# A change to a kernel

A Trainium2 kernel in raw Bass. Each change is traced through the code before it is run; then its result is given, and at the end why.

## The inputs

From the reference program:

~~~python
kernel_name = 'mk_hybrid_d1_jaxref_r8_73b810'
~~~

The reference program's inputs, by name, type and shape:

~~~text
L0_attn_a_x: float32 [8, 512, 128]
L0_attn_a_in_proj_w: float32 [4, 384, 128]
L0_attn_a_in_proj_b: float32 [4, 384]
L0_attn_a_out_proj_w: float32 [4, 128, 128]
L0_attn_a_out_proj_b: float32 [4, 128]
L0_attn_a_ffn1_w: float32 [4, 512, 128]
L0_attn_a_ffn1_b: float32 [4, 512]
L0_attn_a_ffn2_w: float32 [4, 128, 512]
L0_attn_a_ffn2_b: float32 [4, 128]
L0_attn_a_ln1_w: float32 [4, 128]
L0_attn_a_ln1_b: float32 [4, 128]
L0_attn_a_ln2_w: float32 [4, 128]
L0_attn_a_ln2_b: float32 [4, 128]
L0_attn_a_final_w: float32 [128]
L0_attn_a_final_b: float32 [128]
L0_attn_b_W_q: float32 [128, 128]
L0_attn_b_W_k: float32 [128, 128]
L0_attn_b_W_v: float32 [128, 128]
L0_attn_b_W_o: float32 [128, 128]
L0_ffn_centroids: float32 [8, 128]
L0_ffn_Wp: float32 [128, 128]
L0_ffn_bp: float32 [128]
L0_ffn_W1: float32 [8, 128, 512]
L0_ffn_b1: float32 [8, 512]
L0_ffn_W2: float32 [8, 512, 128]
L0_ffn_b2: float32 [8, 128]
~~~

## The kernel

This version passes the check below. Parts that the changes do not touch are left out, as marked.

~~~python
import math
from contextlib import ExitStack
import numpy as np
import concourse.bass as bass
from concourse import mybir
F32 = mybir.dt.float32
BF16 = mybir.dt.bfloat16
ALU = mybir.AluOpType
ACT = mybir.ActivationFunctionType
AX = mybir.AxisListType
P = 128
D = 128
T = 512
TT = T // P
JOBS = 8
H, HD = 16, 8
LAYERS = 4
FT = 4
E = 8
EPS = 1e-5
NEG = -3.0e38
NPART = 3
ROW_ALIBI = NPART * NPART * HD
N_ALIBI = 12
ROW_MAX = 96
ROWS = ROW_MAX + NPART
LOADS = NPART + NPART * NPART
PAIRS = H // 2
QUADS = H // 4
CPP = 5
CHUNKS = PAIRS * CPP
CPQ = 2 * CPP
HCOLS = 1280
SKEW = 2 * CPP
AP_QKV, AP_WO, AP_BV, AP_BO, AP_COL, AP_N = 0, 384, 512, 640, 768, 772
FP_W1, FP_W2, FP_B2, FP_COL, FP_N = 0, 512, 1024, 1152, 1158
BP_N = 6 * D
MP_C, MP_WP, MP_BP, MP_B1, MP_N = 0, 8, 136, 137, 137 + 32
def _plain(eng):
    eng.get_value_cache().nocache = True
def hybrid_kernel(nc, x, apack, fpack, final, bpack, mpack, b2e, w1e, w2e,
                  alibi, rope, out, part_scr):
    ctx = ExitStack()
    with ctx:
        def sb(name, shape, dt=F32):
            return ctx.enter_context(nc.sbuf_tensor(name, shape, dt))
        def sem(name):
            return ctx.enter_context(nc.semaphore(name))
# ... lines 49 to 52 left out
        mask_b = sb("mask_b", [P, P], BF16)
        half = sb("half", [P, TT])
        mhalf = sb("mhalf", [P, TT])
        ones = sb("ones", [P, P])
# ... lines 57 to 76 left out
        QS = [sb(f"QS{i}", [P, H, T], BF16) for i in range(2)]
        KS = [sb(f"KS{i}", [P, H, T], BF16) for i in range(2)]
        V = [sb(f"V{i}", [P, TT, H, HD + 1]) for i in range(3)]
        big = sb("big", [P, 12288])
        Pq = [big[:, n * 4 * HCOLS:(n + 1) * 4 * HCOLS].rearrange("p (h c) -> p h c", h=4) for n in range(2)]
        W1 = big[:, 0:4096].rearrange("p (e f) -> p e f", e=E)
        W2 = big[:, 4096:8192].rearrange("p (e f d) -> p e f d", e=E, f=FT)
        hT = [big[:, 8192 + 2048 * n:8192 + 2048 * (n + 1)].rearrange("p (f t) -> p f t", f=FT) for n in range(2)]
        mx = sb("mx", [P, H, 10])
        mneg = sb("mneg", [P, TT, H])
        mres = sb("mres", [P, TT, H])
        mparts = sb("mparts", [P, TT, P], BF16)
        mT = sb("mT", [NPART * H, T], BF16)
        spare = sb("spare", [P, 1])
        OT = sb("OT", [P, QUADS, T])
        rl = sb("rl", [P, H])
        attn = sb("attn", [P, TT, D])
        attnT = sb("attnT", [P, T])
        xload = resid[:].rearrange("p k (t d) -> p k t d", t=TT)
        xpT, sqT = qk[:, 0, :], qk[:, 1, :]
        cproj = sb("cproj", [P, E])
        cn = sb("cn", [P, 3, E])
        R = sb("R", [P, TT, E + 1])
# ... lines 100 to 105 left out
        bank = [ctx.enter_context(nc.psum_tensor(f"bank{i}", [P, T], F32)) for i in range(8)]
# ... lines 107 to 109 left out
        bankH, bankY = bank[0:4], bank[4:6]
        const_done = sem("const_done")
        const_zero = sem("const_zero")
        pv_clear = sem("pv_clear")
        load_const = sem("load_const")
        alibi_loaded = sem("alibi_loaded")
        alibi_cleared = sem("alibi_cleared")
        x_loaded = sem("x_loaded")
        xr_loaded = [sem(f"xr_loaded{n}") for n in range(2)]
        apack_loaded = sem("apack_loaded")
        fpack_loaded = sem("fpack_loaded")
        mw_loaded = sem("mw_loaded")
        bqs_ready = sem("bqs_ready")
        ln_step = sem("ln_step")
        rstd_ready = sem("rstd_ready")
        xn_ready = sem("xn_ready")
        xt_ready = sem("xt_ready")
        xnT_ready = sem("xnT_ready")
        init_step = sem("init_step")
# ... lines 129 to 138 left out
        p3_ready = sem("p3_ready")
        parts_stored = sem("parts_stored")
        stack_loaded = [sem(f"stack_loaded{g}") for g in range(QUADS)]
        a_ready = sem("a_ready")
# ... lines 143 to 157 left out
        o_ready = sem("o_ready")
        x_added = sem("x_added")
        h_ready = sem("h_ready")
        gelu_done = sem("gelu_done")
        y_ready = sem("y_ready")
        f_added = sem("f_added")
        eh_ready = sem("eh_ready")
        egelu_done = sem("egelu_done")
# ... lines 166 to 170 left out
        cproj_pow = sem("cproj_pow")
        cproj_ready = sem("cproj_ready")
        xp_ready = sem("xp_ready")
        xpT_ready = sem("xpT_ready")
# ... lines 175 to 182 left out
        out_ready = sem("out_ready")
# ... lines 184 to 186 left out
            def __init__(self, eng, s, n, each):
                self.eng, self.s, self.base, self.each, self.k = eng, s, n * each, each, 0
            def link(self, ins, wait=True):
                ins.then_inc(self.s, 1)
                self.k += 1
                assert self.k <= self.each
                if wait:
                    self.eng.wait_ge(self.s, self.base + self.k)
            def end(self):
                assert self.k == self.each, (self.k, self.each)
        def tiles(buf, J):
            if isinstance(J, int):
                return buf[:, J * TT:(J + 1) * TT, :]
            return buf[:, bass.ds(J * TT, TT), :]
        def tile1(buf, J, t):
            if isinstance(J, int):
                return buf[:, J * TT + t, :]
            return buf[:, bass.ds(J * TT + t, 1), :].rearrange("p a d -> p (a d)")
        A_CHUNKS = [[(0, 0, 3)], [(0, 0, 2), (0, 384, 0)], [(1, 0, 3)], [(1, 0, 2), (1, 384, 0)],
                    [(0, 0, 1), (1, 256, 1)]]
        B_CHUNKS = [[(0, 0, 0)], [(0, 0, 1), (0, 384, 3)], [(1, 0, 0)], [(1, 0, 1), (1, 384, 3)],
                    [(0, 0, 2), (1, 256, 2)]]
        KT_COL = [0, 512, 1024, 896]
        def iterations(base, job_a, job_b, extras):
            for i in range(-2, JOBS + 1):
                for pos in range(CHUNKS):
                    a_glob = (i + 1) * CHUNKS + pos + SKEW
                    ja, ca = divmod(a_glob, CHUNKS)
                    for what, rel, at in extras:
                        if at == (pos, 0) and 0 <= i + rel < JOBS:
                            what(base, i + rel)
                    if 0 <= ja < JOBS and job_a:
                        job_a(base, ja, ca)
                    if 0 <= i < JOBS and job_b:
                        job_b(base, i, pos)
                    for what, rel, at in extras:
                        if at == (pos, 1) and 0 <= i + rel < JOBS:
                            what(base, i + rel)
        ROPE_EACH = 4
        @block.tensor
        def _(pe):
            mm = nc.tensor.matmul
            def transposes(X, L):
                pe.wait_ge(xn_ready, L + 1)
                for t in range(TT):
                    last = nc.tensor.transpose(bankF[:, t * P:(t + 1) * P], xn[:, t, :], ident[:])
                last.then_inc(xt_ready, 1)
            def attention(base, X0, L0, rope_job):
                w = bp_sb if rope_job else ap_sb
                wq, wk, wv, wo = ([0, 256, 512, 640] if rope_job else [0, 128, 256, AP_WO])
                def xt(b, j):
                    if j >= 1:
                        pe.wait_ge(v_ready, b + j)
                    transposes(X0 + j, L0 + j)
                def project(b, j, k):
                    if k == 0:
                        pe.wait_ge(xnT_ready, X0 + j + 1)
                    else:
                        pe.wait_ge(qk_ready, 2 * (b + j) + 1)
                    mm(bankF[:], ap_sb[:, k * D:(k + 1) * D], xnT[:], start=True, stop=True).then_inc(proj_ready, 1)
                def project_rope(b, j, k):
                    if k == 0:
                        pe.wait_ge(xnT_ready, X0 + j + 1)
                    else:
                        pe.wait_ge(rproj_used, ROPE_EACH * j + k)
                    mm(bankF[:], bp_sb[:, k * D:(k + 1) * D], xnT[:], start=True, stop=True).then_inc(rproj_ready, 1)
                def project_v(b, j):
                    if rope_job:
                        pe.wait_ge(rproj_used, ROPE_EACH * (j + 1))
                        wv = bp_sb[:, 4 * D:5 * D]
                    else:
                        pe.wait_ge(qk_ready, 2 * (b + j) + 2)
                        wv = ap_sb[:, 2 * D:3 * D]
                    for t in range(TT):
                        last = mm(bankF[:, t * D:(t + 1) * D], xnT[:, t * P:(t + 1) * P], wv, start=True, stop=True)
                    last.then_inc(proj_ready, 1)
# ... lines 263 to 288 left out
                def pv(b, j, g):
                    pe.wait_ge(exp_done, CHUNKS * (b + j) + CPQ * (g + 1))
                    if g == 0:
                        pe.wait_ge(v_ready, b + j + 1)
                    if j > 0 or g > 0:
                        pe.wait_ge(ot_done, QUADS * (b + j) + g)
                    for kt in range(TT):
                        for h in range(4):
                            last = mm(bankPV[32 * h:32 * h + HD + 1, kt * P:T], V[j % 3][:, kt, 4 * g + h, :],
                                      Pq[g % 2][:, h, KT_COL[kt]:KT_COL[kt] + T - kt * P],
                                      start=(kt == 0), stop=(kt == TT - 1))
                    last.then_inc(pv_done, 1)
                def ot_transposes(b, j, t):
                    if t == 0:
                        pe.wait_ge(ot_done, QUADS * (b + j + 1))
                        if j + 1 < JOBS:
                            pe.wait_ge(mT_ready, b + j + 2)
                        else:
                            pe.wait_ge(x_added, 2 * (b + j) - 1)
                    else:
                        pe.wait_ge(norm_done, TT * (b + j) + t)
                    for g in range(QUADS):
                        last = nc.tensor.transpose(bankR[:, g * P:(g + 1) * P], OT[:, g, t * P:(t + 1) * P], ident[:])
                    last.then_inc(otT_ready, 1)
                def attn_transposes(b, j):
                    pe.wait_ge(norm_done, TT * (b + j + 1))
                    for t in range(TT):
                        last = nc.tensor.transpose(bankR[:, t * P:(t + 1) * P], attn[:, t, :], ident[:])
                    last.then_inc(attnT_made, 1)
                def out_project(b, j):
                    pe.wait_ge(attnT_ready, b + j + 1)
                    wo = bp_sb[:, 5 * D:6 * D] if rope_job else ap_sb[:, AP_WO:AP_WO + D]
                    for t in range(TT):
                        last = mm(bankR[:, t * D:(t + 1) * D], attnT[:, t * P:(t + 1) * P], wo, start=True, stop=True)
                    last.then_inc(o_ready, 1)
                def max_transposes(b, j):
                    pe.wait_ge(mparts_ready, b + j + 1)
                    if j >= 2:
                        pe.wait_ge(x_added, 2 * (b + j - 2) + 1)
                    elif j == 1:
                        pe.wait_ge(mT_ready, b + 1)
                    for t in range(TT):
                        last = nc.tensor.transpose(mT_ps[:, t * P:(t + 1) * P],
                                                   mparts[:, t, :], ident_b[:])
                    last.then_inc(mT_made, 1)
# ... lines 334 to 345 left out
            def hidden(xT, w1, f, banks_free, ready):
                banks_free()
                for ft in range(FT):
                    last = mm(bankH[ft][:], w1(ft), xT[:], start=True, stop=True).then_inc(ready, 1)
            def ffn(L):
                F0 = L * JOBS
                X0, L0 = 16 * L + JOBS, 16 * L + 2 * JOBS
                def xt(j):
                    if j >= 1:
                        pe.wait_ge(xnT_ready, X0 + j)
                    transposes(X0 + j, L0 + j)
                def up(j):
                    pe.wait_ge(xnT_ready, X0 + j + 1)
                    if j == 0:
                        pe.wait_ge(fpack_loaded, 16 * (L + 1))
                    if j >= 1:
                        pe.wait_ge(gelu_done, FT * (F0 + j))
                    for ft in range(FT):
                        mm(bankH[ft][:], fp_sb[:, FP_W1 + ft * P:FP_W1 + (ft + 1) * P], xnT[:],
                           start=True, stop=True).then_inc(h_ready, 1)
                def down(j):
                    pe.wait_ge(gelu_done, FT * (F0 + j + 1))
                    if j >= 2:
                        pe.wait_ge(f_added, 2 * (F0 + j - 1) - 1)
                    for t in range(TT):
                        for ft in range(FT):
                            last = mm(bankY[j % 2][:, t * D:(t + 1) * D], hT[j % 2][:, ft, t * P:(t + 1) * P],
                                      fp_sb[:, FP_W2 + ft * D:FP_W2 + (ft + 1) * D],
                                      start=(ft == 0), stop=(ft == FT - 1))
                    last.then_inc(y_ready, 1)
                xt(0)
                for j in range(JOBS):
                    up(j)
                    if j + 1 < JOBS:
                        xt(j + 1)
                    if j >= 1:
                        down(j - 1)
                down(JOBS - 1)
            def experts(round_, X0, L0):
                def xt(M):
                    pe.wait_ge(xnT_ready, X0 + M)
                    pe.wait_ge(xn_ready, L0 + M + 1)
                    for t in range(TT):
                        last = nc.tensor.transpose(bankF[:, t * P:(t + 1) * P], xn[:, t, :], ident[:])
                    last.then_inc(xt_ready, 1)
                def up(M, xT, e):
                    EI = M * E + e
                    pe.wait_ge(egelu_done, FT * EI)
                    for ft in range(FT):
                        mm(bankH[ft][:], W1[:, e, ft * P:(ft + 1) * P], xT[:],
                           start=True, stop=True).then_inc(eh_ready, 1)
                def down(M, e, first):
                    EI = M * E + e
                    pe.wait_ge(egelu_done, FT * (EI + 1))
                    if not (first and e < 2):
                        pe.wait_ge(ey_used, EI - 1)
                    for t in range(TT):
                        for ft in range(FT):
                            last = mm(bankY[e % 2][:, t * D:(t + 1) * D], hT[e % 2][:, ft, t * P:(t + 1) * P],
                                      W2[:, e, ft, :], start=(ft == 0), stop=(ft == FT - 1))
                    last.then_inc(ey_ready, 1)
                def route(M, xT):
                    pe.wait_ge(b2_added, M)
                    mm(bankR[:], mp_sb[:, MP_WP:MP_WP + D], xT[:], start=True, stop=True).then_inc(xp_ready, 1)
                def route2(M):
                    pe.wait_ge(xpT_ready, 2 * (M + 1))
                    for t in range(TT):
                        mm(bankR[:, t * 16:t * 16 + E], xpT[:, t * P:(t + 1) * P], cproj[:], start=True, stop=True)
                        last = mm(bankR[:, t * 16 + E:t * 16 + E + 1], sqT[:, t * P:(t + 1) * P], ones[:, 0:1],
                                  start=True, stop=True)
                    last.then_inc(r_ready, 1)
                def bias1(M, p):
                    pe.wait_ge(comb_ready, M + 1)
                    for t in range(TT):
                        last = nc.tensor.transpose(bankR[0:E, t * P:(t + 1) * P], comb[p][:, t, :], ident[:])
                    last.then_inc(combT_made, 1)
                def bias2(M):
                    pe.wait_ge(combT_ready, M + 1)
                    for t in range(TT):
                        last = mm(bankR[:, t * D:(t + 1) * D], combT[:, t * P:(t + 1) * P], b2_sb[:],
                                  start=True, stop=True)
                    last.then_inc(b2_ready, 1)
                if round_ == 0:
                    pe.wait_ge(c_step, 1)
                    pe.wait_ge(xn_ready, L0 + 1)
                    mm(bankR[:, 0:E], ones[:], cn[:, 0, :], start=True, stop=True).then_inc(c_made, 1)
                    pe.wait_ge(cproj_ready, 1)
                pe.wait_ge(mw_loaded, 32 * (round_ + 1))
                M0 = round_ * JOBS
                xt(M0)
                def job(M, p, first, last):
                    xT = [xnT, xnT2][p]
                    pe.wait_ge(xnT_ready, X0 + M + 1)
                    route(M, xT)
                    up(M, xT, 0)
                    route2(M)
                    up(M, xT, 1)
                    down(M, 0, first)
                    up(M, xT, 2)
                    down(M, 1, first)
                    bias1(M, p)
                    up(M, xT, 3)
                    bias2(M)
                    down(M, 2, first)
                    for e in range(4, E):
                        up(M, xT, e)
                        down(M, e - 1, first)
                        if e == 5 and not last:
                            xt(M + 1)
                    down(M, E - 1, first)
# ... lines 456 to 475 left out
        def _(act):
            A = nc.scalar.activation
            def evac_x(X, dst):
                act.wait_ge(xt_ready, X + 1)
                A(dst[:], bankF[:], ACT.Copy).then_inc(xnT_ready, 1)
            def attention(base, X0, rope_job):
                def xnt(b, j):
                    act.wait_ge(xt_ready, X0 + j + 1)
                    if rope_job:
                        A(xnT[:], bankF[:], ACT.Copy).then_inc(xnT_ready, 1)
                    else:
                        A(xnT[:], bankF[:], ACT.Identity, bias=ap_sb[:, AP_COL + 1:AP_COL + 2],
                          scale=ap_sb[:, AP_COL:AP_COL + 1]).then_inc(xnT_ready, 1)
                def evac_qk(b, j, k):
                    act.wait_ge(proj_ready, 3 * (b + j) + k + 1)
                    if k == 0:
                        act.wait_ge(p3_ready, 2 * (b + j))
                    if k == 0:
                        A(qk[:, 0, :], bankF[:], ACT.Identity, bias=bqs[:], scale=1.0 / math.sqrt(HD)).then_inc(qk_ready, 1)
                    else:
                        A(qk[:, 1, :], bankF[:], ACT.Identity,
                          bias=ap_sb[:, AP_COL + 3:AP_COL + 4]).then_inc(qk_ready, 1)
                def exps(b, j, c):
                    pair, k = divmod(c, CPP)
                    g = pair // 2
                    if c % CPQ == 0 and (j > 0 or g >= 2):
                        act.wait_ge(pv_done, QUADS * (b + j) + g - 1)
                    act.wait_ge(b_ready, CHUNKS * (b + j) + c + 1)
                    bk = bankB[(CHUNKS * j + c) % 3]
                    h0 = 2 * (pair % 2)
                    if k < 4:
                        dst = Pq[g % 2][:, h0 + k // 2, (k % 2) * T:(k % 2) * T + T]
                        src = bk[:]
                    else:
                        dst = Pq[g % 2][:, h0:h0 + 2, 2 * T:HCOLS]
                        src = bk[:].rearrange("p (h c) -> p h c", h=2)
                    A(dst, src, ACT.Exp).then_inc(exp_done, 1)
                def evac_ot(b, j, g):
                    act.wait_ge(pv_done, QUADS * (b + j) + g + 1)
                    if g == 0 and j > 0:
                        act.wait_ge(otT_ready, TT * (b + j))
                    A(OT[:, g, :], bankPV[:], ACT.Copy).then_inc(ot_done, 1)
                def evac_attn(b, j):
                    act.wait_ge(attnT_made, b + j + 1)
                    A(attnT[:], bankR[:], ACT.Copy).then_inc(attnT_ready, 1)
                extras = [(xnt, 2, (1, 1))]
                if not rope_job:
                    extras += [(lambda b, j, k=k: evac_qk(b, j, k), 2, (4 + 3 * k, 1)) for k in range(2)]
                extras += [(lambda b, j: evac_ot(b, j, 3), -1, (4, 1))]
                extras += [(lambda b, j, g=g: evac_ot(b, j, g), 0, (10 * g + 14, 1)) for g in range(3)]
                extras += [(evac_attn, -1, (16, 1))]
                iterations(base, None, exps, extras)
# ... lines 528 to 536 left out
                def ffn_x(j):
                    act.wait_ge(xt_ready, X0 + j + 1)
                    if j == 0:
                        act.wait_ge(fpack_loaded, 16 * (L + 1))
                    else:
                        act.wait_ge(h_ready, FT * (F0 + j))
                    A(xnT[:], bankF[:], ACT.Identity, bias=fp_sb[:, FP_COL + 1:FP_COL + 2],
                      scale=fp_sb[:, FP_COL:FP_COL + 1]).then_inc(xnT_ready, 1)
                def ffn_gelu(j):
                    if j >= 2:
                        act.wait_ge(y_ready, F0 + j - 1)
                    for ft in range(FT):
                        act.wait_ge(h_ready, FT * (F0 + j) + ft + 1)
                        A(hT[j % 2][:, ft, :], bankH[ft][:], ACT.Gelu,
                          bias=fp_sb[:, FP_COL + 2 + ft:FP_COL + 3 + ft]).then_inc(gelu_done, 1)
# ... lines 552 to 556 left out
            def experts(round_, X0):
                def job(M, p, first, last):
                    act.wait_ge(xp_ready, M + 1)
                    A(xpT, bankR[:], ACT.Identity, bias=mp_sb[:, MP_BP:MP_BP + 1]).then_inc(xpT_ready, 1)
                    A(sqT, bankR[:], ACT.Square, bias=mp_sb[:, MP_BP:MP_BP + 1]).then_inc(xpT_ready, 1)
                    for e in range(E):
                        EI = M * E + e
                        if not (first and e < 2):
                            act.wait_ge(ey_ready, EI - 1)
                        for ft in range(FT):
                            act.wait_ge(eh_ready, FT * EI + ft + 1)
                            A(hT[e % 2][:, ft, :], bankH[ft][:], ACT.Gelu,
                              bias=mp_sb[:, MP_B1 + e * FT + ft:MP_B1 + e * FT + ft + 1]).then_inc(egelu_done, 1)
                        if e == 2:
                            act.wait_ge(combT_made, M + 1)
                            A(combT[:], bankR[0:E, :], ACT.Copy).then_inc(combT_ready, 1)
                        if e == 5 and not last:
                            evac_x(X0 + M + 1, [xnT2, xnT][p])
                M0 = round_ * JOBS
# ... lines 576 to 588 left out
        def _(dve):
            v = nc.vector
            def ln_stats(n, J, src=None):
                ch = Chain(dve, ln_step, n, 3)
                rows = tiles(xs, J) if src is None else src
                for t in range(TT):
                    row = tile1(xs, J, t) if src is None else src[:, t, :]
                    last = v.bn_stats(stats[:, t, :], row)
                ch.link(last)
                v.tensor_copy(spare[:], half[:, 0:1])
                for t in range(TT):
                    last = v.bn_aggr(mv[:, t, :], stats[:, t, :])
                ch.link(last)
                ch.link(v.tensor_scalar(veps[:], mv[:, :, 1], EPS, None, ALU.add), wait=False)
                ch.end()
            def ln_apply(n, J, src=None, dst=None):
                dve.wait_ge(rstd_ready, n + 1)
                for t in range(TT):
                    row = tile1(xs, J, t) if src is None else src[:, t, :]
                    to = xn[:, t, :] if dst is None else dst[:, t, :]
                    last = v.tensor_scalar(to, row, mv[:, t, 0:1], rstd[:, t:t + 1], ALU.subtract, ALU.mult)
                last.then_inc(xn_ready, 1)
            def attention(base, X0, L0, j0_stream, rope_job):
                def lns(b, j):
                    ln_stats(L0 + j, j)
                def lna(b, j):
                    if j >= 1:
                        dve.wait_ge(xt_ready, X0 + j)
                    ln_apply(L0 + j, j)
                def split1(b, j, k):
                    dve.wait_ge(qk_ready, 2 * (b + j) + k + 1)
                    dve.wait_ge(parts_stored, 96 * (b + j))
                    v.tensor_copy(parts[:, k, 0, :], qk[:, k, :]).then_inc(p1_ready, 1)
                def split2(b, j, k):
                    dve.wait_ge(r1_ready, 2 * (b + j) + k + 1)
                    v.tensor_copy(parts[:, k, 1, :], resid[:, k, :]).then_inc(p2_ready, 1)
                def rotate(b, j, n):
                    k = n // 2
                    dve.wait_ge(rproj_ready, ROPE_EACH * j + n + 1)
                    if n % 2 == 0:
                        if k == 0:
                            dve.wait_ge(p3_ready, 2 * (b + j))
                        v.tensor_tensor(qk[:, k, :], bankF[:], rope_sb[:, 2 * k, :], ALU.mult).then_inc(rproj_used, 1)
                    else:
                        v.tensor_tensor(rtmp[:, k, :], bankF[:], rope_sb[:, 2 * k + 1, :],
                                        ALU.mult).then_inc(rproj_used, 1)
                        dve.wait_ge(rproj_used, ROPE_EACH * j + n + 1)
                        v.tensor_tensor(qk[:, k, :], qk[:, k, :], rtmp[:, k, :], ALU.add).then_inc(qk_ready, 1)
                        split1(b, j, k)
                def take_v(b, j):
                    dve.wait_ge(proj_ready, (96 + j + 1) if rope_job else 3 * (b + j) + 3)
                    dst = V[j % 3][:, :, :, 0:HD]
                    src = bankF[:].rearrange("p (t h d) -> p t h d", t=TT, h=H)
                    if j >= 3:
                        dve.wait_ge(pv_done, QUADS * (b + j - 2))
                    if rope_job:
                        v.tensor_copy(dst, src).then_inc(v_ready, 1)
                    else:
                        bias = ap_sb[:, AP_BV:AP_BV + D].rearrange("p (h d) -> p h d", h=H)
                        v.tensor_tensor(dst, src, bias.unsqueeze(1).broadcast_to([P, TT, H, HD]),
                                        ALU.add).then_inc(v_ready, 1)
                def maxima(b, j, c):
                    pair, k = divmod(c, CPP)
                    dve.wait_ge(a_ready, CHUNKS * (b + j) + c + 1)
                    bk = bankA[c % 2]
                    if k < 4:
                        h = 2 * pair + k // 2
                        dst = mx[:, h, 4 * (k % 2):4 * (k % 2) + 4]
                        src = bk[:].rearrange("p (n c) -> p n c", n=4)
                    else:
                        dst = mx[:, 2 * pair:2 * pair + 2, 8:10]
                        src = bk[:].rearrange("p (h n c) -> p h n c", h=2, n=2)
                    v.tensor_reduce(dst, src, axis=AX.X, op=ALU.max).then_inc(a_used, 1)
# ... lines 662 to 675 left out
                def evac_max(b, j):
                    dve.wait_ge(mT_made, b + j + 1)
                    if j >= 1:
                        dve.wait_ge(m_loaded, 48 * (b + j))
                    v.tensor_copy(mT[:], mT_ps[0:NPART * H, :]).then_inc(mT_ready, 1)
                def normalise(b, j, t):
                    dve.wait_ge(otT_ready, TT * (b + j) + t + 1)
                    heads = bankR[:].rearrange("p (h c) -> p h c", h=H)
                    ch = Chain(dve, norm_step, TT * (b + j) + t, 1)
                    ch.link(v.reciprocal(rl[:], heads[:, :, HD]))
                    ch.end()
                    if t == 0 and j > 0:
                        dve.wait_ge(attnT_made, b + j)
                    v.tensor_tensor(attn[:, t, :].rearrange("p (h d) -> p h d", h=H), heads[:, :, 0:HD],
                                    rl[:].unsqueeze(2).broadcast_to([P, H, HD]), ALU.mult).then_inc(norm_done, 1)
                def add_x(b, j):
                    dve.wait_ge(o_ready, b + j + 1)
                    rows = tiles(xs, j)
                    o = bankR[:].rearrange("p (t d) -> p t d", t=TT)
                    v.tensor_tensor(rows, rows, o, ALU.add).then_inc(x_added, 1)
                    dve.wait_ge(x_added, 2 * (b + j) + 1)
                    if rope_job:
                        v.tensor_copy(spare[:], half[:, 0:1]).then_inc(x_added, 1)
                    else:
                        bo = ap_sb[:, AP_BO:AP_BO + D].unsqueeze(1).broadcast_to([P, TT, D])
                        v.tensor_tensor(rows, rows, bo, ALU.add).then_inc(x_added, 1)
                extras = []
                if rope_job:
                    extras += [(lambda b, j, n=n: rotate(b, j, n), 2, (4 + 2 * n, 1)) for n in range(4)]
                    extras += [(lambda b, j: split2(b, j, 0), 2, (11, 1)), (take_v, 2, (13, 1)),
                               (lambda b, j: split2(b, j, 1), 2, (15, 1))]
                else:
# ... lines 708 to 716 left out
            def ffn(L):
                F0, X0, L0 = L * JOBS, 16 * L + JOBS, 16 * L + 2 * JOBS
                def ln(j):
                    ln_stats(L0 + j, j)
                    dve.wait_ge(xt_ready, X0 + j)
                    ln_apply(L0 + j, j)
                def add(j):
                    dve.wait_ge(y_ready, F0 + j + 1)
                    rows = tiles(xs, j)
                    y = bankY[j % 2][:].rearrange("p (t d) -> p t d", t=TT)
                    v.tensor_tensor(rows, rows, y, ALU.add).then_inc(f_added, 1)
                    dve.wait_ge(f_added, 2 * (F0 + j) + 1)
                    b2 = fp_sb[:, FP_B2:FP_B2 + D].unsqueeze(1).broadcast_to([P, TT, D])
                    v.tensor_tensor(rows, rows, b2, ALU.add).then_inc(f_added, 1)
                dve.wait_ge(x_added, 2 * (F0 + JOBS))
                dve.wait_ge(fpack_loaded, 16 * (L + 1))
                ln(0)
                for j in range(JOBS):
                    if j + 1 < JOBS:
                        ln(j + 1)
                    if j >= 1:
                        add(j - 1)
                add(JOBS - 1)
                dve.wait_ge(f_added, 2 * (F0 + JOBS))
            def experts(round_, X0, L0):
                ROUTE = 22
                cnb = cn[:, 2, :]
                def route(M, p):
# ... lines 745 to 748 left out
                    def b8(x):
                        return x.unsqueeze(2).broadcast_to([P, TT, E])
                    def row8(x):
                        return x.unsqueeze(1).broadcast_to([P, TT, E])
# ... lines 753 to 778 left out
                    def e88(x):
                        return x.rearrange("p t (e j) -> p t e j", e=E)
                    v.tensor_tensor(e88(lt), aj, ae, ALU.is_lt)
                    ch.link(v.tensor_tensor(e88(eq), aj, ae, ALU.is_equal))
                    trib = tri[:].rearrange("p e j -> p (e j)").unsqueeze(1).broadcast_to([P, TT, E * E])
                    ch.link(v.tensor_tensor(rk, eq, trib, ALU.mult))
                    ch.end()
                    return lt, eq, rk, sel, a, root, tt_, w, mn, ws
                def route2(M, p, vals):
                    lt, eq, rk, sel, a, root, tt_, w, mn, ws = vals
                    ch = Chain(dve, c_step, M, 11)
                    ch.base = ch.base + 4
                    def b8(x):
                        return x.unsqueeze(2).broadcast_to([P, TT, E])
                    ch.link(v.tensor_tensor(lt, lt, rk, ALU.add))
                    ch.link(v.tensor_reduce(sel, lt.rearrange("p t (e j) -> p t e j", e=E), axis=AX.X, op=ALU.add))
# ... lines 795 to 806 left out
                def ln(M, J):
                    ln_stats(L0 + M, J)
                    dve.wait_ge(xt_ready, X0 + M)
                    ln_apply(L0 + M, J)
                def job(M, J, p, last):
                    vals = route(M, p)
                    route2(M, p, vals)
                    for e in range(E):
                        EI = M * E + e
                        if e == 1:
                            dve.wait_ge(b2_ready, M + 1)
                            rows = tiles(xs, J)
                            v.tensor_tensor(rows, rows, bankR[:].rearrange("p (t d) -> p t d", t=TT),
                                            ALU.add).then_inc(b2_added, 1)
                            dve.wait_ge(b2_added, M + 1)
                        dve.wait_ge(ey_ready, EI + 1)
                        for t in range(TT):
                            row = tile1(xs, J, t)
                            ins = v.scalar_tensor_tensor(out=row, in0=bankY[e % 2][:, t * D:(t + 1) * D],
                                                         scalar=comb[p][:, t, e:e + 1], in1=row,
                                                         op0=ALU.mult, op1=ALU.add)
                        ins.then_inc(ey_used, 1)
                        dve.wait_ge(ey_used, EI + 1)
                        if e == 3 and not last:
                            ln(M + 1, J + 1)
                    if round_ == 1:
                        v.tensor_copy(spare[:], half[:, 0:1]).then_inc(out_ready, 1)
                M0 = round_ * JOBS
                ln(M0, 0)
                if round_ == 0:
                    n = [0]
                    def step(ins):
                        n[0] += 1
                        ins.then_inc(cproj_step, 1)
                        dve.wait_ge(cproj_step, n[0])
                    c = mp_sb[:, MP_C:MP_C + E]
# ... lines 843 to 848 left out
                    step(v.tensor_scalar(cn[:, 1, :], cn[:, 1, :], 1e-7, None, ALU.max))
                    step(v.reciprocal(cn[:, 1, :], cn[:, 1, :]))
                    step(v.tensor_scalar(cn[:, 1, :], cn[:, 1, :], 0.95, 1.0, ALU.mult, ALU.min))
                    step(v.tensor_tensor(cproj[:], c, cn[:, 1, :], ALU.mult))
                    step(v.tensor_tensor(cn[:, 2, :], cn[:, 2, :], cn[:, 1, :], ALU.mult))
                    step(v.tensor_tensor(cn[:, 2, :], cn[:, 2, :], cn[:, 1, :], ALU.mult))
                    step(v.tensor_scalar(cn[:, 2, :], cn[:, 2, :], 0.99, None, ALU.min))
                    ch.link(v.tensor_scalar(cn[:, 1, :], cn[:, 2, :], -1.0, 1.0, ALU.mult, ALU.add))
                    ch.link(v.tensor_copy(cn[:, 0, :], cn[:, 2, :]))
                    v.tensor_copy(spare[:], half[:, 0:1]).then_inc(cproj_ready, 1)
                job(M0, 0, 0, False)
                job(M0 + 1, 1, 1, False)
                with dve.Fori(0, 2) as it:
                    _plain(dve)
                    job(M0 + 2 + it * 2, 2 + it * 2, 0, False)
                    job(M0 + 3 + it * 2, 3 + it * 2, 1, False)
                job(M0 + 6, 6, 0, False)
                job(M0 + 7, 7, 1, True)
            v.memset(bankPV[:], 0.0).then_inc(pv_clear, 1)
            dve.wait_ge(const_done, 11)
            dve.wait_ge(load_const, 16 * 6)
            dve.wait_ge(x_loaded, 16)
            for j in range(JOBS):
                ln_stats(j, j)
                ln_apply(j, j, dst=tiles(xs, j))
                dve.wait_ge(xn_ready, j + 1)
            with dve.Fori(0, LAYERS) as L:
                _plain(dve)
                dve.wait_ge(apack_loaded, 16 * (L + 1))
                attention(L * JOBS, 16 * L, 16 * L + JOBS, 0, False)
                ffn(L)
            for j in range(JOBS):
                rows = tiles(xs, j)
                ln_stats(72 + j, j)
                ln_apply(72 + j, j, dst=rows)
                dve.wait_ge(xn_ready, 73 + j)
                ch = Chain(dve, fin_step, j, 3)
                fw = fin_sb[:, 0:D].unsqueeze(1).broadcast_to([P, TT, D])
                fb = fin_sb[:, D:2 * D].unsqueeze(1).broadcast_to([P, TT, D])
                ch.link(v.tensor_tensor(rows, rows, fw, ALU.mult))
                ch.link(v.tensor_tensor(rows, rows, fb, ALU.add))
# ... lines 890 to 893 left out
            attention(32, 72, 88, 0, True)
            dve.wait_ge(x_added, 80)
            experts(1, 72, 88)
        @block.gpsimd
        def _(pool):
# ... lines 899 to 912 left out
            g.affine_select(out=tri[:], in_=tri[:], compare_op=ALU.is_gt, fill=0.0, base=0,
                            pattern=[[1, E], [-1, E]], channel_multiplier=0).then_inc(const_done, 1)
            g.memset(half[:], 0.5).then_inc(const_done, 1)
            g.memset(mhalf[:], -0.5).then_inc(const_done, 1)
            g.memset(ones[:], 1.0).then_inc(const_done, 1)
# ... lines 918 to 934 left out
            def rsqrt(n, ex=None):
                pool.wait_ge(ln_step, 3 * n + 3)
                g.tensor_tensor(rstd[:], veps[:], mhalf[:], ALU.pow).then_inc(rstd_ready, 1)
            def attention(base, L0):
                def split(b, j, k):
                    n = 2 * (b + j) + k
                    pool.wait_ge(p1_ready, n + 1)
                    g.tensor_tensor(resid[:, k, :], qk[:, k, :], parts[:, k, 0, :], ALU.subtract).then_inc(r1_ready, 1)
                def split3(b, j, k):
                    n = 2 * (b + j) + k
                    pool.wait_ge(p2_ready, n + 1)
                    g.tensor_tensor(parts[:, k, 2, :], resid[:, k, :], parts[:, k, 1, :],
                                    ALU.subtract).then_inc(p3_ready, 1)
                extras = [(lambda b, j: split(b, j, 0), 2, (5, 1)), (lambda b, j: split(b, j, 1), 2, (8, 1)),
                          (lambda b, j: split3(b, j, 0), 2, (10, 1)), (lambda b, j: split3(b, j, 1), 2, (13, 1)),
                          (lambda b, j: rsqrt(L0 + j), 3, (36, 1))]
                rsqrt(L0)
                iterations(base, None, None, extras)
            def experts(round_, L0):
                def job(M, last):
                    pool.wait_ge(route_step, 22 * M + 2)
                    g.tensor_tensor(s4[:, 1, :], s4[:, 0, :], half[:], ALU.pow).then_inc(route_pow, 1)
                    pool.wait_ge(route_step, 22 * M + 20)
                    g.tensor_tensor(s8[:, 5, :, :], s8[:, 4, :, :],
                                    half[:].unsqueeze(2).broadcast_to([P, TT, E]), ALU.pow).then_inc(route_pow, 1)
                    if not last:
                        rsqrt(L0 + M + 1)
# ... lines 962 to 982 left out
            for j in range(JOBS):
                rsqrt(72 + j)
            pool.wait_ge(x_added, 2 * LAYERS * JOBS)
            for i in range(2):
                g.dma_start(QS[i][ROW_ALIBI:ROW_ALIBI + N_ALIBI, :, :], alibi[2]).then_inc(alibi_cleared, 16)
# ... lines 988 to 991 left out
        def _(sp):
            xv = x.rearrange("b (t p) d -> p (b t) d", p=P)
            ov = out.rearrange("b (t p) d -> p (b t) d", p=P)
            sp.dma_start(xs[:], xv).then_inc(x_loaded, 16)
            for dst, src in ((fin_sb, final), (bp_sb, bpack), (mp_sb, mpack), (b2_sb, b2e)):
                sp.dma_start(dst[:], src).then_inc(load_const, 16)
            sp.dma_start(rope_sb[:, 0:2, :], rope[:, 0:2, :]).then_inc(load_const, 16)
            sp.dma_start(rope_sb[:, 2:4, :], rope[:, 2:4, :]).then_inc(load_const, 16)
            def attention(base):
                def store(b, j):
                    for k in range(2):
                        sp.wait_ge(p3_ready, 2 * (b + j) + k + 1)
                        for a in range(NPART):
                            sp.dma_start(part_scr[j % 2, k, a], parts[:, k, a, :]).then_inc(parts_stored, 16)
                def load(b, j, q):
                    if q == 0:
                        sp.wait_ge(parts_stored, 96 * (b + j + 1))
                    if j >= 2:
                        sp.wait_ge(b_ready, CHUNKS * (b + j - 2) + CPQ * (q + 1))
                    for a in range(NPART):
                        for k, S in ((0, QS), (1, KS)):
                            src = part_scr[j % 2, k, a].rearrange("(d h) t -> d (h t)", d=HD)
                            src = src[:, q * 4 * T:(q + 1) * 4 * T]
                            if k == 0:
                                s3 = src.unsqueeze(0).broadcast_to([NPART, HD, 4 * T])
                                dst = S[j % 2][a * 24:(a + 1) * 24, 4 * q:4 * q + 4, :]
                                sp.dma_start(dst, s3).then_inc(stack_loaded[q], 16)
                            else:
                                for r in range(NPART):
                                    dst = S[j % 2][r * 24 + a * 8:r * 24 + a * 8 + 8, 4 * q:4 * q + 4, :]
                                    sp.dma_start(dst, src).then_inc(stack_loaded[q], 16)
                def load_max(b, j):
                    sp.wait_ge(mT_ready, b + j + 1)
                    for a in range(NPART):
                        sp.dma_start(QS[j % 2][ROW_MAX + a:ROW_MAX + a + 1, :, :],
                                     mT[a * H:(a + 1) * H, :]).then_inc(m_loaded, 16)
                extras = [(store, 2, (14, 1)), (lambda b, j: load(b, j, 0), 2, (15, 1)),
                          (lambda b, j: load(b, j, 1), 2, (20, 1)), (lambda b, j: load(b, j, 2), 2, (30, 1)),
                          (load_max, 1, (35, 1)), (lambda b, j: load(b, j, 3), 2, (39, 1))]
                iterations(base, None, None, extras)
            with sp.Fori(0, LAYERS) as L:
                _plain(sp)
                sp.wait_ge(x_added, 16 * L)
                sp.dma_start(ap_sb[:], apack[bass.ds(L, 1)].rearrange("a p n -> p (a n)")).then_inc(apack_loaded, 16)
                sp.wait_ge(f_added, 16 * L)
                sp.dma_start(fp_sb[:], fpack[bass.ds(L, 1)].rearrange("a p n -> p (a n)")).then_inc(fpack_loaded, 16)
                sp.wait_ge(alibi_loaded, 64)
                attention(L * JOBS)
            sp.wait_ge(x_added, 2 * LAYERS * JOBS)
            for j in range(JOBS):
                if j >= 2:
                    sp.wait_ge(fin_step, 3 * (j - 1))
                sp.dma_start(xload[:, j % 2, :, :], xv[:, j * TT:(j + 1) * TT, :]).then_inc(xr_loaded[j % 2], 16)
            def load_experts():
                sp.dma_start(big[:, 0:4096], w1e).then_inc(mw_loaded, 16)
                sp.dma_start(big[:, 4096:8192], w2e).then_inc(mw_loaded, 16)
            load_experts()
            sp.wait_ge(alibi_cleared, 32)
            attention(32)
            sp.wait_ge(x_added, 80)
            load_experts()
            for j in range(JOBS):
                sp.wait_ge(out_ready, j + 1)
                sp.dma_start(ov[:, j * TT:(j + 1) * TT, :], xs[:, j * TT:(j + 1) * TT, :]).then_inc(stored, 16)
            sp.wait_ge(stored, 16 * JOBS)
def constants():
    import ml_dtypes
    def split(a):
        p1 = a.astype(ml_dtypes.bfloat16).astype(np.float32)
        p2 = (a - p1).astype(ml_dtypes.bfloat16).astype(np.float32)
        return [p1, p2, (a - p1 - p2)]
    return split
def kernel(**inputs):
    import concourse.bacc as _bacc
    from concourse.bass_utils import run_bass_kernel_spmd as _run
    a = {k[3:] if k.startswith("L0_") else k: np.asarray(v) for k, v in inputs.items()}
    f = np.float32
    dh = np.arange(D).reshape(H, HD).T.reshape(-1)
    swap = (np.arange(D) ^ 1)[dh]
    def rep(v):
        return np.broadcast_to(v[..., None, :], (*v.shape[:-1], P, v.shape[-1]))
    wi = a["attn_a_in_proj_w"].reshape(LAYERS, 3, D, D)
    bi = a["attn_a_in_proj_b"].reshape(LAYERS, 3, D)
    T21 = (0, 2, 1)
    apack = np.concatenate([
        wi[:, 0][:, dh].transpose(T21), wi[:, 1][:, dh].transpose(T21), wi[:, 2].transpose(T21),
        a["attn_a_out_proj_w"].transpose(T21), rep(bi[:, 2]), rep(a["attn_a_out_proj_b"]),
        a["attn_a_ln1_w"][:, :, None], a["attn_a_ln1_b"][:, :, None],
        bi[:, 0][:, dh][:, :, None], bi[:, 1][:, dh][:, :, None]], axis=2)
    fpack = np.concatenate([
        a["attn_a_ffn1_w"].transpose(T21),
        a["attn_a_ffn2_w"].reshape(LAYERS, D, FT, P).transpose(0, 3, 2, 1).reshape(LAYERS, P, FT * D),
        rep(a["attn_a_ffn2_b"]), a["attn_a_ln2_w"][:, :, None], a["attn_a_ln2_b"][:, :, None],
        a["attn_a_ffn1_b"].reshape(LAYERS, FT, P).transpose(T21)], axis=2)
    final = np.concatenate([rep(a["attn_a_final_w"]), rep(a["attn_a_final_b"])], axis=1)
    wq, wk = a["attn_b_W_q"], a["attn_b_W_k"]
    bpack = np.concatenate([wq[dh].T, wq[swap].T, wk[dh].T, wk[swap].T, a["attn_b_W_v"].T, a["attn_b_W_o"].T], axis=1)
    mpack = np.concatenate([a["ffn_centroids"].T, a["ffn_Wp"], a["ffn_bp"][:, None],
                            a["ffn_b1"].reshape(E, FT, P).transpose(2, 0, 1).reshape(P, E * FT)], axis=1)
    w1e = a["ffn_W1"].transpose(1, 0, 2).reshape(P, E * T)
    w2e = a["ffn_W2"].reshape(E, FT, P, D).transpose(2, 0, 1, 3).reshape(P, E * FT * D)
    def part(v):
        return (v.view(np.uint32) & np.uint32(0xFFFF0000)).view(f)
    slopes = ((2.0 ** -0.5) ** np.arange(1, H + 1)).astype(f)
    s1 = part(slopes)
    s2 = part(slopes - s1)
    s3 = slopes - s1 - s2
    pos = np.arange(T)
    hi, lo = (pos // 8 * 8).astype(f), (pos % 8).astype(f)
    alibi = np.zeros((3, N_ALIBI, H, T), f)
    for n, s in enumerate((s1, s2, s3)):
        for m, p in enumerate((hi, lo)):
            r = 2 * n + m
            alibi[0, r], alibi[1, r] = s[:, None], p[None]
            alibi[0, 6 + r], alibi[1, 6 + r] = p[None], -s[:, None]
    at = np.minimum(pos, 255).astype(f)
    theta = (10000.0 ** (-2.0 * np.arange(HD // 2, dtype=f) / HD)).astype(f)
    ang = at[None, :] * theta[:, None]
    cos, sin = np.cos(ang).astype(f), np.sin(ang).astype(f)
    dim = np.repeat(np.arange(HD), H)
    C, S = cos[dim // 2], sin[dim // 2] * np.where(dim % 2 == 0, -1, 1)[:, None].astype(f)
    r8 = f(1.0 / math.sqrt(HD))
    rope = np.stack([C * r8, S * r8, C, S], axis=1).astype(f)
    arrays = dict(x=a["attn_a_x"], apack=apack, fpack=fpack, final=final, bpack=bpack, mpack=mpack,
                  b2e=a["ffn_b2"], w1e=w1e, w2e=w2e, alibi=alibi, rope=rope)
    arrays = {f"in_{k}": np.ascontiguousarray(v) for k, v in arrays.items()}
    nc = _bacc.Bacc("TRN2", target_bir_lowering=False, num_devices=1)
    args = [nc.dram_tensor(k, v.shape, F32, kind="ExternalInput").ap() for k, v in arrays.items()]
    out = nc.dram_tensor("out_x", [JOBS, T, D], F32, kind="ExternalOutput").ap()
    part_scr = nc.dram_tensor("part_scr", [2, 2, NPART, P, T], BF16, kind="Internal").ap()
# ... lines 1122 to 1125 left out
~~~

## The check

Each version is built for the chip and then run in the instruction-level simulator with its race detector on. The run must end, and the outputs must be finite and agree with the reference within bounds. A version can fail by a data race, a semaphore race, a deadlock, NaN or inf, wrong values, a read of memory that it has not written, or a refusal by the build. The simulator fills memory that was never written with NaN and refuses most reads of bytes that still belong to an earlier tile. The race detector takes semaphore waits and drains, with what follows from them, as order. Queue order serves between TensorE's matmuls and transposes, except in the row-tile case below; on another engine it does not order a compute instruction's write after an earlier compute instruction's read, whatever the distance. It also counts as data races, when nothing orders them, two engines on one PSUM bank and 32-partition quadrant, reads included; two matmuls from different row tiles of one tiling mode into one bank and quadrant; and two Pool instructions in which different Q7 cores both read or both write the same 16 partitions, the cores being counted from each operand's start partition. A wait on an engine's compute instruction covers its earlier compute instructions. Most reads of SBUF or PSUM bytes last written under another tensor's name are refused, padding included.

## Change 1, to the kernel above

~~~diff
--- before.py
+++ after.py
@@ -87,7 +87,7 @@
         mres = sb("mres", [P, TT, H])
         mparts = sb("mparts", [P, TT, P], BF16)
         mT = sb("mT", [NPART * H, T], BF16)
-        spare = sb("spare", [P, 1])
+        spare = sb("spare", [P, 4])
         OT = sb("OT", [P, QUADS, T])
         rl = sb("rl", [P, H])
         attn = sb("attn", [P, TT, D])
@@ -116,6 +116,8 @@
         alibi_cleared = sem("alibi_cleared")
         x_loaded = sem("x_loaded")
         xr_loaded = [sem(f"xr_loaded{n}") for n in range(2)]
+        apack_free = sem("apack_free")
+        fpack_free = sem("fpack_free")
         apack_loaded = sem("apack_loaded")
         fpack_loaded = sem("fpack_loaded")
         mw_loaded = sem("mw_loaded")
@@ -488,7 +490,7 @@
                           scale=ap_sb[:, AP_COL:AP_COL + 1]).then_inc(xnT_ready, 1)
                 def evac_qk(b, j, k):
                     act.wait_ge(proj_ready, 3 * (b + j) + k + 1)
-                    if k == 0:
+                    if k == 0 and j >= 1:
                         act.wait_ge(p3_ready, 2 * (b + j))
                     if k == 0:
                         A(qk[:, 0, :], bankF[:], ACT.Identity, bias=bqs[:], scale=1.0 / math.sqrt(HD)).then_inc(qk_ready, 1)
@@ -595,7 +597,7 @@
                     row = tile1(xs, J, t) if src is None else src[:, t, :]
                     last = v.bn_stats(stats[:, t, :], row)
                 ch.link(last)
-                v.tensor_copy(spare[:], half[:, 0:1])
+                v.tensor_copy(spare[:, 0:1], half[:, 0:1])
                 for t in range(TT):
                     last = v.bn_aggr(mv[:, t, :], stats[:, t, :])
                 ch.link(last)
@@ -617,7 +619,8 @@
                     ln_apply(L0 + j, j)
                 def split1(b, j, k):
                     dve.wait_ge(qk_ready, 2 * (b + j) + k + 1)
-                    dve.wait_ge(parts_stored, 96 * (b + j))
+                    if j >= 1:
+                        dve.wait_ge(parts_stored, 96 * (b + j))
                     v.tensor_copy(parts[:, k, 0, :], qk[:, k, :]).then_inc(p1_ready, 1)
                 def split2(b, j, k):
                     dve.wait_ge(r1_ready, 2 * (b + j) + k + 1)
@@ -626,7 +629,7 @@
                     k = n // 2
                     dve.wait_ge(rproj_ready, ROPE_EACH * j + n + 1)
                     if n % 2 == 0:
-                        if k == 0:
+                        if k == 0 and j >= 1:
                             dve.wait_ge(p3_ready, 2 * (b + j))
                         v.tensor_tensor(qk[:, k, :], bankF[:], rope_sb[:, 2 * k, :], ALU.mult).then_inc(rproj_used, 1)
                     else:
@@ -695,7 +698,7 @@
                     v.tensor_tensor(rows, rows, o, ALU.add).then_inc(x_added, 1)
                     dve.wait_ge(x_added, 2 * (b + j) + 1)
                     if rope_job:
-                        v.tensor_copy(spare[:], half[:, 0:1]).then_inc(x_added, 1)
+                        v.tensor_copy(spare[:, 0:1], half[:, 0:1]).then_inc(x_added, 1)
                     else:
                         bo = ap_sb[:, AP_BO:AP_BO + D].unsqueeze(1).broadcast_to([P, TT, D])
                         v.tensor_tensor(rows, rows, bo, ALU.add).then_inc(x_added, 1)
@@ -830,7 +833,7 @@
                         if e == 3 and not last:
                             ln(M + 1, J + 1)
                     if round_ == 1:
-                        v.tensor_copy(spare[:], half[:, 0:1]).then_inc(out_ready, 1)
+                        v.tensor_copy(spare[:, 0:1], half[:, 0:1]).then_inc(out_ready, 1)
                 M0 = round_ * JOBS
                 ln(M0, 0)
                 if round_ == 0:
@@ -855,7 +858,7 @@
                     step(v.tensor_scalar(cn[:, 2, :], cn[:, 2, :], 0.99, None, ALU.min))
                     ch.link(v.tensor_scalar(cn[:, 1, :], cn[:, 2, :], -1.0, 1.0, ALU.mult, ALU.add))
                     ch.link(v.tensor_copy(cn[:, 0, :], cn[:, 2, :]))
-                    v.tensor_copy(spare[:], half[:, 0:1]).then_inc(cproj_ready, 1)
+                    v.tensor_copy(spare[:, 0:1], half[:, 0:1]).then_inc(cproj_ready, 1)
                 job(M0, 0, 0, False)
                 job(M0 + 1, 1, 1, False)
                 with dve.Fori(0, 2) as it:
@@ -868,6 +871,8 @@
             dve.wait_ge(const_done, 11)
             dve.wait_ge(load_const, 16 * 6)
             dve.wait_ge(x_loaded, 16)
+            v.tensor_copy(spare[:, 1:2], half[:, 0:1]).then_inc(apack_free, 1)
+            v.tensor_copy(spare[:, 2:3], half[:, 0:1]).then_inc(fpack_free, 1)
             for j in range(JOBS):
                 ln_stats(j, j)
                 ln_apply(j, j, dst=tiles(xs, j))
@@ -876,7 +881,10 @@
                 _plain(dve)
                 dve.wait_ge(apack_loaded, 16 * (L + 1))
                 attention(L * JOBS, 16 * L, 16 * L + JOBS, 0, False)
+                dve.wait_ge(x_added, 2 * JOBS * (L + 1))
+                v.tensor_copy(spare[:, 1:2], half[:, 0:1]).then_inc(apack_free, 1)
                 ffn(L)
+                v.tensor_copy(spare[:, 2:3], half[:, 0:1]).then_inc(fpack_free, 1)
             for j in range(JOBS):
                 rows = tiles(xs, j)
                 ln_stats(72 + j, j)
@@ -1031,9 +1039,9 @@
                 iterations(base, None, None, extras)
             with sp.Fori(0, LAYERS) as L:
                 _plain(sp)
-                sp.wait_ge(x_added, 16 * L)
+                sp.wait_ge(apack_free, L + 1)
                 sp.dma_start(ap_sb[:], apack[bass.ds(L, 1)].rearrange("a p n -> p (a n)")).then_inc(apack_loaded, 16)
-                sp.wait_ge(f_added, 16 * L)
+                sp.wait_ge(fpack_free, L + 1)
                 sp.dma_start(fp_sb[:], fpack[bass.ds(L, 1)].rearrange("a p n -> p (a n)")).then_inc(fpack_loaded, 16)
                 sp.wait_ge(alibi_loaded, 64)
                 attention(L * JOBS)
@@ -1054,13 +1062,6 @@
                 sp.wait_ge(out_ready, j + 1)
                 sp.dma_start(ov[:, j * TT:(j + 1) * TT, :], xs[:, j * TT:(j + 1) * TT, :]).then_inc(stored, 16)
             sp.wait_ge(stored, 16 * JOBS)
-def constants():
-    import ml_dtypes
-    def split(a):
-        p1 = a.astype(ml_dtypes.bfloat16).astype(np.float32)
-        p2 = (a - p1).astype(ml_dtypes.bfloat16).astype(np.float32)
-        return [p1, p2, (a - p1 - p2)]
-    return split
 def kernel(**inputs):
     import concourse.bacc as _bacc
     from concourse.bass_utils import run_bass_kernel_spmd as _run
~~~

### Trace

**Step 1. The hunks in order.**
- `spare` grows from [P, 1] to [P, 4], 12 bytes more per partition.
- Semaphores `apack_free` and `fpack_free` are new.
- `evac_qk` (ScalarE): the wait `p3_ready >= 2*(b+j)` is kept only for j >= 1.
- `ln_stats`, `add_x`, `job` and the cproj tail: the dummy copy now names `spare[:, 0:1]`.
- `split1` (VectorE): the wait `parts_stored >= 96*(b+j)` is kept only for j >= 1.
- `rotate` (VectorE, rope job): the `p3_ready` wait is kept only for j >= 1.
- VectorE start: two copies, into `spare[:, 1:2]` and `spare[:, 2:3]`, increment the two new semaphores.
- VectorE layer loop: after attention, a wait `x_added >= 2*JOBS*(L+1)` and a copy incrementing `apack_free`; after `ffn(L)`, a copy incrementing `fpack_free`.
- SP layer loop: waits on `x_added` and `f_added` become `apack_free >= L+1` and `fpack_free >= L+1`.
- `constants()` is deleted.

**Step 2. Operands and space.** The new copies read `half[:, 0:1]`, fp32 [P, 1], and write [P, 1] fp32 columns in SBUF. One SBUF input each is legal for VectorE. `half` is written on Pool with a `const_done` increment, and VectorE has passed `dve.wait_ge(const_done, 11)` before the first new copy. Growth is tiny, so no sum is needed. Each old copy still writes one column, so shapes match. `spare` has no printed reader.

**Step 3. Do the repeated writes to `spare` conflict?** Columns 0, 1 and 2 are disjoint bytes. Column 1 is written at the start and then once per layer; between two such writes stand many VectorE self-waits, for example `ch.link(last)` on `ln_step`, and a wait on a later VectorE instruction covers earlier ones. Column 2 likewise, with all of attention and `ffn` between. Column 0 keeps its old pattern.

**Step 4. Counts of `apack_free`.** Increments: 1 at the start, then 1 per layer. SP at L=0 needs 1 (start); L=1 needs 2, after attention(0); L=3 needs 4, after attention(2). The final value 5 is not waited for. The only incrementer printed is VectorE, in order, so no other increment can satisfy a wait. `fpack_free`: L=0 needs 1; L=1 needs 2, after `ffn(0)`; L=3 needs 4. Same shape.

**Step 5. Can the start deadlock?** SP now needs VectorE's start copies before its first apack load. VectorE waits for `const_done` 11, `load_const` 96 and `x_loaded` 16. SP issues x, four packs and two rope loads (6 × 16 = 96) ahead of its loop. Pool's constants are partly left out, but the printed ones wait for nothing from apack. In layer L, SP reaches the fpack wait having issued apack L; VectorE's copy for it comes at the end of `ffn(L-1)`, whose inputs were loaded one trip earlier. No cycle.

**Step 6. Is `ap_sb` free when SP reloads it?** Before, SP waited for `x_added >= 16*L`. Now VectorE waits for `x_added >= 16*(L+1)` at the end of layer L, then increments. VectorE's own last read is the bias add in `add_x`, which makes the final `x_added` increment; `add_x` itself waits only for `2*(b+j)+1`, but the copy that increments `apack_free` is a later VectorE compute instruction, so SP's wait on it covers that read. TensorE's `wo` reads precede `o_ready`, which `add_x` awaits. ScalarE's reads in `xnt` and `evac_qk` precede `xnT_ready` and `qk_ready`, on the same path. The old edge survives by transitivity. SP's loads into `QS`/`KS` for j < 2, which have no `b_ready` wait, also keep that edge.

**Step 7. Is `fp_sb` free?** `ffn` ends with `dve.wait_ge(f_added, 2 * (F0 + JOBS))`, 16 at L=0, and the copy follows it. ScalarE's gelu reads reach it by `gelu_done`, `y_ready` and `add`. Closed.

**Step 8. `evac_qk` at j=0: can ScalarE overwrite `qk` while Pool still reads it?** At L=1 the dropped wait was `p3_ready >= 16`. The readers are VectorE `split1` and Pool `split` of job 7 in layer 0. `split2` on VectorE waits for `r1_ready`, the increment of Pool `split`. ScalarE's write needs `proj_ready`, from a projection needing `xnT_ready`, `xt_ready` and `xn_ready` of the new layer. `xn_ready` follows `dve.wait_ge(rstd_ready, n + 1)`, and Pool's `rsqrt(L0)` for the new layer is issued after the whole earlier `iterations`. Both readers are ordered.

**Step 9. `resid`, which the old wait also protected.** Pool `split3` of job 7 reads `resid`, and Pool `split` of the next layer's job 0 writes it. Queue order does not serve, and the Trainium skill's GPSIMD page says that consecutive Pool instructions are no barrier between Q7 cores. Is an edge left? `split3` precedes `rsqrt(L0)` on Pool; its `rstd_ready` is awaited by VectorE's `ln_apply(L0, 0)`; that leads through `xn_ready`, TensorE and ScalarE to `qk_ready`, `split1`, `p1_ready` and Pool's wait. A wait on `rsqrt` covers the earlier `split3`. The same path protects `parts[:, k, 1, :]`, which `split3` reads and `split2` rewrites.

**Step 10. `split1` at j=0: can `parts` be overwritten while a store DMA still reads it?** The dropped threshold at L=1 is 96*8 = 768. SP's `load(b, 7, 0)` waits `parts_stored >= 96*(b + j + 1)` = 768, the full sum of 8 × 6 × 16. Later SP issues apack for L=1, and VectorE waits `apack_loaded >= 32` before attention. That DMA was issued after SP's wait, so its completion implies the stores had finished. At L=0 both dropped thresholds were 0.

**Step 11. Rope job, base 32.** Dropped: `p3_ready >= 64` and `parts_stored >= 3072`. SP's last load in layer 3 waits for 96*32 = 3072, then issues the expert loads; TensorE waits `mw_loaded >= 32` before the experts, and VectorE awaits `ey_ready`. Stores are ordered before `rotate`. Pool's layer-3 `split3` precedes the printed `rsqrt(72 + j)`, awaited by `ln_apply(72 + j, ...)` on VectorE ahead of the rope job. The expert uses of `qk` as `xpT`/`sqT` were never covered by `p3_ready`; `route2` on TensorE reads them before its `up`/`down` chain, whose `ey_ready` VectorE awaits.

**Step 12. The rest.** `j` is a Python int in `iterations`, so `j >= 1` is decided while tracing. `constants()` has no printed caller; lines 1122 to 1125 are left out, as are the middles of attention and experts, and nothing is rested on them.

**Step 13. Forecast.** The riskiest access is Pool's `resid` write at j=0, closed by `dve.wait_ge(rstd_ready, n + 1)`; next is `split1` over the stores, closed by `dve.wait_ge(apack_loaded, 16 * (L + 1))`. Counts and values agree, so a pass is expected.

Verdict before the run: it passes the check (chance of passing: 94 in 100).

### Result

The version passed the check.

## Why change 1 passed

A near version failed with a data race:

~~~text
RaceCondition: Single-core race (core 0)
WRITE(spare) without proper synchronization with prior op WRITE(spare) which is DVE instruction #2, but this WRITE is only synchronized with DVE instructions through #0.
Prior Instruction I-25907 : DVE TensorCopy wait:S[x_loaded]>=16 out=[dt.float32@spare_set:[[1, 128], [1, 1]]] in=[dt.float32@half_set:[[4, 128], [1, 1]]]  update:S[apack_free]++1
Current Instruction I-25908 : DVE TensorCopy out=[dt.float32@spare_set:[[1, 128], [1, 1]]] in=[dt.float32@half_set:[[4, 128], [1, 1]]]  update:S[fpack_free]++1
~~~

From that version to this one (the hunks that bear on the fault; 4 others are left out):

~~~diff
--- before.py
+++ after.py
@@ -88,5 +88,5 @@
         mparts = sb("mparts", [P, TT, P], BF16)
         mT = sb("mT", [NPART * H, T], BF16)
-        spare = sb("spare", [P, 1])
+        spare = sb("spare", [P, 4])
         OT = sb("OT", [P, QUADS, T])
         rl = sb("rl", [P, H])
@@ -872,6 +872,6 @@
             dve.wait_ge(load_const, 16 * 6)
             dve.wait_ge(x_loaded, 16)
-            v.tensor_copy(spare[:], half[:, 0:1]).then_inc(apack_free, 1)
-            v.tensor_copy(spare[:], half[:, 0:1]).then_inc(fpack_free, 1)
+            v.tensor_copy(spare[:, 1:2], half[:, 0:1]).then_inc(apack_free, 1)
+            v.tensor_copy(spare[:, 2:3], half[:, 0:1]).then_inc(fpack_free, 1)
             for j in range(JOBS):
                 ln_stats(j, j)
@@ -883,7 +883,7 @@
                 attention(L * JOBS, 16 * L, 16 * L + JOBS, 0, False)
                 dve.wait_ge(x_added, 2 * JOBS * (L + 1))
-                v.tensor_copy(spare[:], half[:, 0:1]).then_inc(apack_free, 1)
+                v.tensor_copy(spare[:, 1:2], half[:, 0:1]).then_inc(apack_free, 1)
                 ffn(L)
-                v.tensor_copy(spare[:], half[:, 0:1]).then_inc(fpack_free, 1)
+                v.tensor_copy(spare[:, 2:3], half[:, 0:1]).then_inc(fpack_free, 1)
             for j in range(JOBS):
                 rows = tiles(xs, j)
~~~

The easiest place to break was the pair of signal copies at the VectorE start. They stand back to back with no wait between them: `v.tensor_copy(spare[:, 1:2], half[:, 0:1]).then_inc(apack_free, 1)` and then the copy into `spare[:, 2:3]` with `fpack_free`. They are safe only because they write different columns of the widened `sb("spare", [P, 4])`.

In the near version `spare` was [P, 1] and both copies wrote `spare[:]`. The message names that pair: I-25907 with `update:S[apack_free]++1`, and I-25908 with `update:S[fpack_free]++1`, a WRITE after a WRITE of the same bytes on one engine. I-25908 is synchronized "only ... through #0", while I-25907 is instruction #2. So the rule, from the message, is that VectorE queue order alone does not order two writes of the same bytes.

Columns 1 and 2 are each rewritten only once per layer. Between two writes stand waits on later VectorE increments, such as `dve.wait_ge(x_added, 2 * JOBS * (L + 1))` and the closing `f_added` wait of `ffn`. Column 0 keeps the old writers.

The reloads themselves hold because the increments that SP awaits are on VectorE copies issued after the last bias adds of `add_x` and `ffn`, and a wait on a compute instruction covers its engine's earlier ones; the other engines' reads reach VectorE as in steps 6 and 7.

The trace in hindsight. The forecast was right. Step 3 decided it: "Columns 0, 1 and 2 are disjoint bytes", with self-waits between repeated writes. The near run confirms that this separation is needed. Step 13 nevertheless ranked `resid` and `split1` as riskiest and left the adjacent copies out.

Recounted: 6 × 16 = 96 loads, 96*8 = 768, 96*32 = 3072, final `apack_free` 1 + 4 = 5; all hold. No step's conclusion is false, but two details are off. In step 6 the added `x_added` wait stands after attention and before `ffn(L)`, not at the end of layer L. In step 11 `up(M, xT, 0)` is issued before `route2`; it is the `down` calls that raise `ey_ready` that all follow it.

The pass settles, for the checker, the dropped `p3_ready` and `parts_stored` waits at j = 0 (steps 8 to 11). Step 5 leaned on Pool constants partly left out, and steps 8 to 11 on an attention body partly left out. Behaviour on a chip: not run.

To carry over. When dummy VectorE copies are added only to raise semaphores, check that any two of them write different bytes or have between them a drain or a wait that covers the earlier copy, since queue order does not order their writes for the race detector.
